# A change to a kernel

A Trainium2 kernel in raw Bass. Each change is traced through the code before it is run; then its result is given, and at the end why.

## The inputs

From the reference program:

~~~python
kernel_name = 'mk_dlrm_tower_d1_rec_r8_a99a77'
~~~

The reference program's inputs, by name, type and shape:

~~~text
dense_ctx: float32 [2048, 16]
ids: int32 [2048, 32]
tbl_0: float32 [125000, 64]
tbl_1: float32 [1000, 64]
tbl_2: float32 [1000, 64]
tbl_3: float32 [1000, 64]
tbl_4: float32 [12500, 64]
tbl_5: float32 [1250, 64]
tbl_6: float32 [12500, 64]
tbl_7: float32 [1250, 64]
tbl_8: float32 [1250, 64]
tbl_9: float32 [1000, 64]
tbl_10: float32 [1000, 64]
tbl_11: float32 [125000, 64]
tbl_12: float32 [12500, 64]
tbl_13: float32 [125000, 64]
tbl_14: float32 [12500, 64]
tbl_15: float32 [1000, 64]
tbl_16: float32 [1000, 64]
tbl_17: float32 [12500, 64]
tbl_18: float32 [12500, 64]
tbl_19: float32 [12500, 64]
tbl_20: float32 [1250, 64]
tbl_21: float32 [12500, 64]
tbl_22: float32 [1000, 64]
tbl_23: float32 [1000, 64]
tbl_24: float32 [1250, 64]
tbl_25: float32 [1000, 64]
tbl_26: float32 [1000, 64]
tbl_27: float32 [1000, 64]
tbl_28: float32 [1250, 64]
tbl_29: float32 [1250, 64]
tbl_30: float32 [1250, 64]
tbl_31: float32 [1000, 64]
W_top1: float32 [512, 512]
b_top1: float32 [512]
W_top2: float32 [512, 256]
b_top2: float32 [256]
W_top3: float32 [256, 1]
L0_rec_w: float32 [496, 64, 64]
~~~

## The kernel

This version passes the check below.

~~~python
from contextlib import ExitStack
import concourse.bass as bass
from concourse import mybir
BATCH, FIELDS, EMBED, CTX = 2048, 32, 64, 16
HID1, HID2 = 512, 256
P = 128
TILE = 512
TILES = BATCH // TILE
SUBS = TILE // P
DUOS, QUADS = FIELDS // 2, FIELDS // 4
PART, BLOCK = EMBED // 2, 32
PAIRS = FIELDS * (FIELDS - 1) // 2
KTILES = 4
MLP_STEPS = HID1 // P + HID2 // P + 1
def pair_index(i, j):
    i, j = min(i, j), max(i, j)
    return i * (FIELDS - 1) - i * (i - 1) // 2 + j - i - 1
def order_groups():
    low = []
    for m in range(13, 1, -1):
        low += [(m, q) for q in range(QUADS - 1, m // 2, -1)]
    low += [(m, q) for q in range(QUADS - 1, 0, -1) for m in (1, 0)]
    groups = [("low", low[k:k + 2]) for k in range(0, len(low), 2)]
    for at, q in ((2, 7), (7, 5), (18, 3), (29, 1)):
        groups.insert(at, ("star", (q, q - 1)))
    return groups
GROUPS = order_groups()
NGROUP = len(GROUPS)
SLOTS4 = 4
def star_units(qa, qb):
    a, b = [4 * qa + k for k in range(4)], [4 * qb + k for k in range(4)]
    return [((a[2], (a[0], a[1])), (a[1], (a[0], a[3]))),
            ((b[0], (b[2], b[3])), (b[1], (b[0], b[3]))),
            ((b[2], (b[1], b[3])), (a[3], (a[0], a[2])))]
UNITS = [(g, p) for g in range(NGROUP) for p in range(4 if GROUPS[g][0] == "low" else 3)]
NUNIT = len(UNITS)
FIRST = [min((u for u, (g, _) in enumerate(UNITS) if g == k), default=NUNIT) for k in range(NGROUP + 1)]
ROUNDS = [(t, g) for t in range(TILES) for g in range(NGROUP)]
def unit0(G):
    t, g = divmod(G, NGROUP)
    return NUNIT * t + FIRST[g]
def sources(u):
    g, p = UNITS[u]
    kind, what = GROUPS[g]
    if kind == "low":
        return (what[p % 2][0],)
    return tuple(side[0] // 2 for side in star_units(*what)[p])
def duos_needed(u):
    g, p = UNITS[u]
    kind, what = GROUPS[g]
    if kind == "low":
        m, q = what[p % 2]
        return (m, 2 * q, 2 * q + 1)
    return tuple({f // 2 for s, fs in star_units(*what)[p] for f in (s, *fs)})
def quad_of(u):
    g, p = UNITS[u]
    return GROUPS[g][1][p % 2][1] if GROUPS[g][0] == "low" else None
ALL_UNITS = range(NUNIT)
FIRST_DUO = [min(u for u in ALL_UNITS if m in duos_needed(u)) for m in range(DUOS)]
FIRST_SOURCE = [min(u for u in ALL_UNITS if m in sources(u)) for m in range(DUOS)]
FINAL_DUO = [max(u for u in ALL_UNITS if m in (sources(u) if GROUPS[UNITS[u][0]][0] == "low" else duos_needed(u))) for m in range(DUOS)]
FIRST_QUAD = [min((u for u in ALL_UNITS if quad_of(u) == q), default=-1) for q in range(QUADS)]
FINAL_QUAD = [max((u for u in ALL_UNITS if quad_of(u) == q), default=-1) for q in range(QUADS)]
STARS = [g for g in range(NGROUP) if GROUPS[g][0] == "star"]
STAR_GROUP = {GROUPS[g][1][0]: g for g in STARS}
FINAL_STAR = {q: FIRST[g] + 2 for q, g in STAR_GROUP.items()}
ROUNDS_KT = NGROUP // KTILES
W_PART, W_STAY, W_RING = 8, 5, 3
PARTS_TILE = NGROUP * SLOTS4 // W_PART
PASSING = [(t, k) for t in range(TILES) for k in range(W_STAY, PARTS_TILE)]
MAIN = 3
P_ROUNDS = 4
PAST = 3
E_SLOTS, MIX_SLOTS = 8, 4
Q_SLOTS = 8
G_SLOTS = 6
COMPARED = (13, 12, 11)
CHUNK = 125
TABLE_ROWS = {26: 1000, 27: 1000, 24: 1250, 25: 1000, 22: 1000, 23: 1000}
OH_PAIRS = 4
CHUNKS = {f: n // CHUNK for f, n in TABLE_ROWS.items()}
COMPARED_FIELDS = [2 * m + x for m in COMPARED for x in range(2)]
MOST_CHUNKS = max(CHUNKS.values())
IOTA = {}
for _n in sorted(set(CHUNKS.values())):
    IOTA[_n] = sum(IOTA_N for IOTA_N in IOTA)
OH_STEPS = [(m, k, [x for x in range(2) if k < CHUNKS[2 * m + x]]) for m in COMPARED
            for k in range(max(CHUNKS[2 * m], CHUNKS[2 * m + 1]))]
OH_MADE = [sum(len(OH_STEPS[j][2]) for j in range(i + 1)) for i in range(len(OH_STEPS))]
ARRIVE = (13, 15, 12, 14, 11, *range(10, -1, -1))
def foldable(g):
    return GROUPS[g][0] == "low"
MLP_AT = (6, 10, 14, 18, 22, 26, 30)
V_FOLDS = sorted((t, g - 1) for t in range(1, TILES) for g in MLP_AT if foldable(g - 1))
UNFOLDED = {0: range(24), 1: (11, 27), 2: (11, 27), 3: (11, 27, 30, 31)}
FOLDS = [(t, g) for t, g in ROUNDS if foldable(g) and g not in UNFOLDED[t] and (t, g) not in V_FOLDS]
def z_row(rr, p, x, n, star):
    return 32 * (2 * (p % 2) + x) + 4 * rr + n + (2 if star and p >= 2 else 0)
def w1_rows():
    rows = [0] * (KTILES * P)
    ctx = 0
    for g, (kind, what) in enumerate(GROUPS):
        kt, rr = divmod(g, ROUNDS_KT)
        if kind == "low":
            for p, (m, q) in enumerate(what):
                for x in range(2):
                    for n in range(4):
                        rows[kt * P + z_row(rr, p, x, n, False)] = pair_index(2 * m + x, 4 * q + n)
        else:
            for p, unit in enumerate(star_units(*what)):
                for x, (s, fs) in enumerate(unit):
                    for n, f in enumerate(fs):
                        rows[kt * P + z_row(rr, p, x, n, True)] = pair_index(s, f)
            for x in range(2):
                for n in range(2):
                    rows[kt * P + z_row(rr, 3, x, n, True)] = PAIRS + ctx
                    ctx += 1
    return rows
DUO_AT = (-9, -7, -5, -3, -1, 1, 3, 5, 7, 9, 11, 13, 15, 17, 19, 21)
def order_events():
    due = {}
    def put(n, event):
        due.setdefault(n, []).append(event)
    for t in range(TILES):
        at, last = {}, 0
        for m in ARRIVE if t == 0 else range(DUOS - 1, -1, -1):
            j = DUOS - 1 - m
            if t == 0:
                n = 0 if m in COMPARED else max(min(FIRST_DUO[m] - 1, unit0(DUO_AT[j] + 1) if j > 12 else NUNIT), 0)
            else:
                n = min(unit0(NGROUP * t + DUO_AT[j]), NUNIT * t + FIRST_DUO[m])
            at[m] = last = max(n, last)
            put(at[m], ("duo", t, m))
        for q in range(QUADS - 1, -1, -1):
            g = STAR_GROUP[q if q % 2 else q + 1]
            put(max(unit0(max(NGROUP * t + g - 2 - q % 2, 0)), at[2 * q], at[2 * q + 1]), ("mix", t, q))
        if t:
            for n, g in enumerate(MLP_AT):
                put(unit0(NGROUP * t + g), ("mlp", t - 1, n))
    ev = []
    for G, (t, g) in enumerate(ROUNDS):
        for u in range(FIRST[g], FIRST[g + 1]):
            ev += due.get(NUNIT * t + u, [])
            ev.append(("unit", t, u))
        ev.append(("end", t, g))
        if G >= PAST:
            pt, pg = ROUNDS[G - PAST]
            ev.append(("reduce", pt, pg))
            if pg % ROUNDS_KT == ROUNDS_KT - 1:
                ev.append(("z", pt, pg // ROUNDS_KT))
    ev += [("reduce", *ROUNDS[-k]) for k in range(PAST, 0, -1)] + [("z", TILES - 1, KTILES - 1)]
    return ev + [("mlp", TILES - 1, n) for n in range(MLP_STEPS)]
EVENTS = order_events()
EVICTED, X_FREE, MIXED, TRANSPOSED, KEPT = {}, {}, {}, {}, {}
_x = 0
for _e in EVENTS:
    if _e[0] in ("duo", "mlp"):
        EVICTED[_e] = len(EVICTED) + 1
        X_FREE[_e] = _x
        if _e[0] == "mlp" or _e[1] or _e[2] not in COMPARED:
            _x = EVICTED[_e]
    if _e[0] == "duo":
        TRANSPOSED[_e[1:]] = len(TRANSPOSED) + 1
        if _e[2] > 1:
            KEPT[_e[1:]] = len(KEPT) + 1
    elif _e[0] == "mix":
        MIXED[_e] = len(MIXED) + 1
GATHERED_DUOS = [_e[1:] for _e in EVENTS if _e[0] == "duo" and (_e[1] or _e[2] not in COMPARED)]
RING = {duo: n for n, duo in enumerate(GATHERED_DUOS)}
DUO_GATHERS = 2 * SUBS
FREE_ROUNDS, FREE_GATHERS, PACE, LEAD = 20, 128, 0.67, 3
PASSES, DUOS_DUE, DUE, NEEDED = 0, 0, [], []
for _kind, _t, _n in EVENTS:
    if _kind == "end":
        DUE.append(PASSES)
        NEEDED.append(DUO_GATHERS * DUOS_DUE)
    DUOS_DUE += _kind == "duo" and (_t, _n) in RING
    PASSES += {"unit": 1, "reduce": 2.3 - ((_t, _n) in FOLDS or (_t, _n) in V_FOLDS), "mlp": 4.2 if _n < MLP_STEPS - 1 else 2.2,
               "duo": 0.8}.get(_kind, 0)
def gathers_before(G):
    folds = len([1 for t, g in FOLDS if FREE_ROUNDS <= NGROUP * t + g < G])
    return max(FREE_GATHERS + int(PACE * (DUE[G] - DUE[FREE_ROUNDS])) - folds, NEEDED[min(G + LEAD, NGROUP * TILES - 1)])
def dlrm_tower(nc, const, spread, ids, ids_c, wsrc, w1, w2, w3, b1, b2, ctx_t, tables, out):
    F32, I32 = mybir.dt.float32, mybir.dt.int32
    ALU, ACT = mybir.AluOpType, mybir.ActivationFunctionType
    LOW, UP = slice(0, EMBED), slice(EMBED, P)
    with ExitStack() as stack:
        def sb(name, shape, dt=F32):
            return stack.enter_context(nc.sbuf_tensor(name, shape, dt))
        def sem(name):
            return stack.enter_context(nc.semaphore(name))
        const_sb = sb("const_sb", [P, const.shape[1]])
        ident = const_sb[:, 0:P]
        sel_duo = const_sb[:, P:P + 62]
        sel_quad = const_sb[:, P + 62:P + 122]
        idx = sb("idx", [P, TILES, FIELDS * SUBS], I32)
        emb = sb("emb", [P, G_SLOTS, SUBS, P])
        e_t = sb("e_t", [P, E_SLOTS + MIX_SLOTS, TILE])
        quad_t = sb("quad_t", [P, Q_SLOTS, 2, TILE])
        w_sb = sb("w_sb", [P, (W_STAY + W_RING) * W_PART, P])
        prod = sb("prod", [P, 8 * P_ROUNDS, TILE])
        z_sb = sb("z_sb", [P, 2, KTILES, TILE])
        h1 = sb("h1", [P, HID1 // P, TILE])
        h2 = sb("h2", [P, HID2 // P, TILE])
        w1_sb = sb("w1_sb", [P, KTILES, HID1])
        w2_sb = sb("w2_sb", [P, HID1 // P, HID2])
        w3_sb = sb("w3_sb", [P, HID2 // P])
        b1_sb = sb("b1_sb", [P, HID1 // P])
        b2_sb = sb("b2_sb", [P, HID2 // P])
        main_ps = stack.enter_context(nc.psum_tensor("main_ps", [P, 2 * MAIN, TILE], F32))
        z_ps = stack.enter_context(nc.psum_tensor("z_ps", [P, TILE], F32))
        x_ps = stack.enter_context(nc.psum_tensor("x_ps", [P, TILE], F32))
        const_in = sem("const_in")
        mlp_in = sem("mlp_in")
        ctx_in = [sem("ctx_in"), sem("ctx_in_last")]
        idx_in = [sem("idx_first"), sem("idx_rest")]
        compare_in = [sem(f"compare_in{m}") for m in COMPARED]
        ids_float = sem("ids_float")
        ids_spread = sem("ids_spread")
        ids_copied = sem("ids_copied")
        table_in = [sem(f"table_in{m}") for m in COMPARED]
        iota_in = sem("iota_in")
        w_in = [sem(f"w_in{k}") for k in range(W_STAY + W_RING)]
        gathered = [sem(f"gathered{s}") for s in range(G_SLOTS)]
        hot_made = sem("hot_made")
        hot_used = sem("hot_used")
        transposed = sem("transposed")
        kept = sem("kept")
        evicted = sem("evicted")
        mixed = sem("mixed")
        mains = sem("mains")
        products = sem("products")
        dma_folded = [sem(f"dma_folded{k}") for k in range(4)]
        v_folded = sem("v_folded")
        reduced = sem("reduced")
        z_out = sem("z_out")
        mlp_ps = sem("mlp_ps")
        y_out = sem("y_out")
        block = stack.enter_context(nc.Block())
        def e_slot(m):
            return (DUOS - 1 - m) % E_SLOTS
        def e_duo(m):
            return e_t[:, e_slot(m), :]
        def two_of_e(first, second):
            flat = e_t[:, :, :].rearrange("p s n -> p (s n)")
            return bass.AP(e_t, TILE * first, [list(flat.ap[0]), [TILE * (second - first), 2], [1, TILE]])
        def star_operand(qa, qb, p):
            if p == 0:
                return two_of_e(e_slot(2 * qa), E_SLOTS)
            if p == 1:
                return two_of_e(e_slot(2 * qb + 1), E_SLOTS + 1)
            return two_of_e(E_SLOTS + 2, E_SLOTS + 3)
        def quad_slot(t, q):
            return ((QUADS - 1) * t + QUADS - 1 - q) % Q_SLOTS
        def mlp_bank(t, n):
            return main_ps[:, n, :] if t == TILES - 1 and n < 2 * MAIN else x_ps[:, :]
        def duo_bank(t, m):
            if t or m not in COMPARED:
                return x_ps[:, :]
            i = COMPARED.index(m)
            return main_ps[:, 2 * MAIN - 2 + i, :] if i < 2 else z_ps[:, :]
        def prod_tile(G, p, x):
            return 8 * (G % P_ROUNDS) + 2 * p + x
        z_flat = z_sb[:, :, :, :].rearrange("p a k n -> p (a k n)")
        h1_flat, h2_flat = h1[:, :, :].rearrange("p k n -> p (k n)"), h2[:, :, :].rearrange("p k n -> p (k n)")
        homes = {26: (h1_flat, 0), 27: (h1_flat, 512), 25: (h1_flat, 1024), 22: (h1_flat, 1536), 23: (h2_flat, 0),
                 24: (z_flat, TILE * len(COMPARED_FIELDS))}
        def table(f):
            home, at = homes[f]
            return home[0:CHUNK, at:at + EMBED * CHUNKS[f]]
        def compared_ids(f):
            i = COMPARED_FIELDS.index(f)
            return z_flat[:, TILE * i:TILE * i + TILE] if i < 2 else z_flat[:, TILE * i:TILE * i + TILE].bitcast(I32)
        ids_int, ids_f = e_t[0:2, E_SLOTS, :].bitcast(I32), e_t[0:2, E_SLOTS + 1, :]
        spread_sb = e_t[0:2, E_SLOTS + 2, 0:2 * P]
        def hot(i, x):
            return prod[0:CHUNK, 8 * (P_ROUNDS - 1) + 2 * (i % OH_PAIRS) + x, :]
        @block.gpsimd
        def _(pool):
            pool.wait_ge(idx_in[0], 16)
            pool.nop(nofuse=True)
            def gather(n, k):
                t, m = GATHERED_DUOS[n]
                if k == 0 and t and GATHERED_DUOS[n - 1][0] == 0:
                    pool.wait_ge(idx_in[1], 16)
                    pool.nop(nofuse=True)
                if k == 0 and n >= G_SLOTS:
                    pool.wait_ge(transposed, TRANSPOSED[GATHERED_DUOS[n - G_SLOTS]])
                    pool.nop(nofuse=True)
                odd, s = divmod(k, SUBS)
                f = 2 * m + odd
                pool.indirect_dma_start(
                    out=emb[:, n % G_SLOTS, s, odd * EMBED:(odd + 1) * EMBED], out_offset=None,
                    in_=tables[f], in_offset=bass.IndirectOffsetOnAxis(
                        ap=idx[:, t, f * SUBS + s:f * SUBS + s + 1], axis=0),
                ).then_inc(gathered[n % G_SLOTS], 16)
            def fold(t, g):
                n = FOLDS.index((t, g))
                s = prod_tile(NGROUP * t + g, 0, 0)
                pool.wait_ge(products, unit0(NGROUP * t + g + 1))
                pool.nop(nofuse=True)
                pool.dma_start(prod[:, s:s + 4, :].rearrange("p a n -> p (a n)"), prod[:, s + 4:s + 8, :].rearrange("p a n -> p (a n)"),
                               accum_op=ALU.add).then_inc(dma_folded[n % 4], 16)
            todo = [(n, k) for n in range(len(GATHERED_DUOS)) for k in range(DUO_GATHERS)]
            total, seen = len(todo), 0
            for kind, t, n in EVENTS:
                if kind == "duo" and (t, n) in RING:
                    while todo and todo[0][0] <= RING[t, n]:
                        gather(*todo.pop(0))
                    seen = RING[t, n] + 1
                elif kind == "end":
                    room = len([k for k in todo if k[0] < seen + G_SLOTS])
                    if NGROUP * t + n >= FREE_ROUNDS:
                        room = min(room, gathers_before(NGROUP * t + n) - (total - len(todo)))
                    for _ in range(room):
                        gather(*todo.pop(0))
                    if (t, n) in FOLDS:
                        fold(t, n)
            for s in range(G_SLOTS):
                pool.wait_ge(gathered[s], 16 * DUO_GATHERS * len([n for n in range(len(GATHERED_DUOS)) if n % G_SLOTS == s]))
        @block.sync
        def _(sp):
            def load_part(k, place):
                sp.dma_start(w_sb[:, W_PART * place:W_PART * place + W_PART, :], wsrc[:, W_PART * k:W_PART * k + W_PART, :])\
                  .then_inc(w_in[place], 16)
            def load_passing(n):
                if n >= W_RING:
                    t, k = PASSING[n - W_RING]
                    sp.wait_ge(mains, unit0(NGROUP * t + 2 * k + 2))
                load_part(PASSING[n][1], W_STAY + n % W_RING)
            def load_ids(i):
                at = TILE * COMPARED_FIELDS.index(2 * COMPARED[i])
                sp.dma_start(z_flat[:, at:at + 2 * TILE].bitcast(I32), ids_c[i:i + 1, :].partition_broadcast(P)).then_inc(compare_in[i], 16)
            def load_tables(i):
                for f in (2 * COMPARED[i], 2 * COMPARED[i] + 1):
                    sp.dma_start(table(f), tables[f].rearrange("(p k) e -> p (k e)", p=CHUNK)).then_inc(table_in[i], 16)
            sp.dma_start(idx[:, 0, :], ids[:, 0, :]).then_inc(idx_in[0], 16)
            sp.dma_start(ids_int, ids_c[0:1, :].rearrange("o (x n) -> (o x) n", x=2)).then_inc(compare_in[0], 16)
            sp.dma_start(spread_sb, spread).then_inc(compare_in[0], 16)
            sp.dma_start(const_sb[:, P + 122:], const[:, P + 122:]).then_inc(iota_in, 16)
            load_tables(0)
            load_ids(1)
            sp.dma_start(const_sb[:, 0:P + 122], const[:, 0:P + 122]).then_inc(const_in, 16)
            load_tables(1)
            load_ids(2)
            load_part(0, 0)
            load_tables(2)
            sp.wait_ge(gathered[0], 16 * DUO_GATHERS)
            for k in range(1, W_STAY):
                load_part(k, k)
            for n in range(W_RING):
                load_passing(n)
            sp.dma_start(idx[:, 1:, :], ids[:, 1:, :]).then_inc(idx_in[1], 16)
            for dst, src in ((w1_sb, w1), (w2_sb, w2)):
                sp.dma_start(dst[:, :, :], src).then_inc(mlp_in, 16)
            for dst, src in ((w3_sb, w3), (b1_sb, b1), (b2_sb, b2)):
                sp.dma_start(dst[:, :], src).then_inc(mlp_in, 16)
            for kind, t, n in EVENTS:
                if kind == "end":
                    if n % 2 and n // 2 >= W_STAY and PASSING.index((t, n // 2)) + W_RING < len(PASSING):
                        load_passing(PASSING.index((t, n // 2)) + W_RING)
                elif kind == "z":
                    for i, g in enumerate(STARS):
                        kt, rr = divmod(g, ROUNDS_KT)
                        if kt != n:
                            continue
                        sp.wait_ge(z_out, KTILES * t + n + 1)
                        for x in range(2):
                            row, f = z_row(rr, 3, x, 0, True), 4 * i + 2 * x
                            sp.dma_start(z_sb[row:row + 2, t % 2, n, :], ctx_t[f:f + 2, t * TILE:(t + 1) * TILE]).then_inc(ctx_in[n == KTILES - 1], 16)
                elif kind == "mlp" and n == MLP_STEPS - 1:
                    sp.wait_ge(evicted, EVICTED["mlp", t, n])
                    sp.dma_start(out[:, t * TILE:(t + 1) * TILE], h1[0:1, 0, :]).then_inc(y_out, 16)
            sp.wait_ge(y_out, 16 * TILES)
        @block.tensor
        def _(pe):
            def transpose_duo(t, m):
                n = RING[t, m]
                pe.wait_ge(gathered[n % G_SLOTS], 16 * DUO_GATHERS * (n // G_SLOTS + 1))
                if n == 0:
                    pe.wait_ge(const_in, 16)
                if X_FREE["duo", t, m]:
                    pe.wait_ge(evicted, X_FREE["duo", t, m])
                for s in range(SUBS):
                    last = nc.tensor.transpose(x_ps[:, s * P:(s + 1) * P], emb[:, n % G_SLOTS, s, :], ident)
                last.then_inc(transposed, 1)
            def spread_ids():
                pe.wait_ge(compare_in[0], 2 * 16)
                pe.wait_ge(ids_float, 1)
                for i in range(2):
                    nc.tensor.matmul(main_ps[:, i, :], spread_sb[:, P * i:P * i + P], ids_f, start=True, stop=True).then_inc(ids_spread, 1)
            def select_duo(m):
                pe.wait_ge(table_in[COMPARED.index(m)], 2 * 16)
                bank = duo_bank(0, m)
                mine = [i for i, step in enumerate(OH_STEPS) if step[0] == m]
                for i in mine:
                    _, k, xs = OH_STEPS[i]
                    pe.wait_ge(hot_made, OH_MADE[i])
                    for x in xs:
                        f = 2 * m + x
                        last = nc.tensor.matmul(bank[EMBED * x:EMBED * x + EMBED, :], table(f)[:, EMBED * k:EMBED * k + EMBED], hot(i, x),
                                                start=(k == 0), stop=(k == CHUNKS[f] - 1))
                    last.then_inc(hot_used, 1)
                pe.wait_ge(hot_used, mine[-1] + 1)
                pe.nop(nofuse=True).then_inc(transposed, 1)
            def main_products(t, u):
                n = NUNIT * t + u
                g, p = UNITS[u]
                for d in range(DUOS - 1, -1, -1):
                    if FIRST_SOURCE[d] == u:
                        if d > 1:
                            pe.wait_ge(kept, KEPT[t, d])
                        else:
                            pe.wait_ge(evicted, EVICTED["duo", t, d])
                if g % 2 == 0 and p == 0:
                    if g // 2 < W_STAY:
                        pe.wait_ge(w_in[g // 2], 16)
                    else:
                        i = PASSING.index((t, g // 2))
                        pe.wait_ge(w_in[W_STAY + i % W_RING], 16 * (i // W_RING + 1))
                if n == 0:
                    pe.wait_ge(ids_copied, 2)
                if n >= MAIN:
                    pe.wait_ge(products, n - MAIN + 1)
                elif n == MAIN - 1:
                    pe.wait_ge(evicted, max(EVICTED["duo", 0, m] for m in COMPARED[:2]))
                slot, w = 2 * (n % MAIN), SLOTS4 * g + p
                if g // 2 >= W_STAY:
                    place = W_STAY + PASSING.index((t, g // 2)) % W_RING
                    w = W_PART * place + SLOTS4 * (g % 2) + p
                kind, what = GROUPS[g]
                if kind == "low":
                    low = up = what[p % 2][0]
                else:
                    low, up = (side[0] // 2 for side in star_units(*what)[p])
                nc.tensor.matmul(main_ps[:, slot, :], w_sb[LOW, w, :], e_duo(low)[LOW, :], start=True, stop=True)
                nc.tensor.matmul(main_ps[:, slot + 1, :], w_sb[UP, w, :], e_duo(up)[UP, :], start=True, stop=True).then_inc(mains, 1)
            def reduce_round(t, g):
                G = NGROUP * t + g
                kt, rr = divmod(g, ROUNDS_KT)
                if rr == 0 and KTILES * t + kt > 0:
                    pe.wait_ge(z_out, KTILES * t + kt)
                elif rr == 0:
                    pe.wait_ge(evicted, EVICTED["duo", 0, COMPARED[2]])
                pe.wait_ge(products, unit0(G + 1))
                star = GROUPS[g][0] == "star"
                if (t, g) in V_FOLDS:
                    pe.wait_ge(v_folded, V_FOLDS.index((t, g)) + 1)
                    units = 2
                elif (t, g) in FOLDS:
                    n = FOLDS.index((t, g))
                    pe.wait_ge(dma_folded[n % 4], 16 * (n // 4 + 1))
                    units = 2
                else:
                    units = 3 if star else 4
                for p in range(units):
                    if star:
                        s = 2 * rr + (p >= 2)
                        lhs = sel_duo[:, 30 - 2 * s:62 - 2 * s]
                    else:
                        lhs = sel_quad[:, 28 - 4 * rr:60 - 4 * rr]
                    for x in range(2):
                        q = 2 * (p % 2) + x
                        last = nc.tensor.matmul(z_ps[32 * q:32 * q + 32, :], lhs, prod[:, prod_tile(G, p, x), :], start=(rr == 0 and p < 2),
                                                stop=(rr == ROUNDS_KT - 1 and p + 2 >= units))
                last.then_inc(reduced, 1)
            def mlp(t, n):
                bank = mlp_bank(t, n)
                if t == 0 and n == 0:
                    pe.wait_ge(mlp_in, 5 * 16)
                pe.wait_ge(evicted, EVICTED["mlp", t, 0] - 1 if t == TILES - 1 and n else X_FREE["mlp", t, n])
                if t == TILES - 1:
                    pe.wait_ge(products, NUNIT * TILES)
                if n == MLP_STEPS - 1:
                    for k in range(HID2 // P):
                        pe.wait_ge(evicted, EVICTED["mlp", t, HID1 // P + k])
                        for c in range(SUBS):
                            last = nc.tensor.matmul(bank[32 * c:32 * c + 1, 0:P], w3_sb[:, k:k + 1], h2[:, k, P * c:P * c + P],
                                                    start=(k == 0), stop=(k == HID2 // P - 1))
                    last.then_inc(mlp_ps, 1)
                    return
                for k in range(KTILES):
                    if n < HID1 // P:
                        if n == 0 and k in (0, KTILES - 1):
                            pe.wait_ge(z_out, KTILES * (t + 1) - (k == 0))
                            rows = len([g for g in STARS if (g // ROUNDS_KT == KTILES - 1) == (k == KTILES - 1)])
                            pe.wait_ge(ctx_in[k == KTILES - 1], 16 * 2 * rows * (t + 1))
                        lhs, rhs, dst = w1_sb[:, k, n * P:(n + 1) * P], z_sb[:, t % 2, k, :], bank
                    else:
                        m = n - HID1 // P
                        if m == 0:
                            pe.wait_ge(evicted, EVICTED["mlp", t, k])
                        lhs, rhs, dst = w2_sb[:, k, m * P:(m + 1) * P], h1[:, k, :], bank
                    last = nc.tensor.matmul(dst, lhs, rhs, start=(k == 0), stop=(k == KTILES - 1))
                last.then_inc(mlp_ps, 1)
            spread_ids()
            for kind, t, n in EVENTS:
                if kind == "duo" and (t, n) in RING:
                    transpose_duo(t, n)
                elif kind == "duo":
                    select_duo(n)
                elif kind == "unit":
                    main_products(t, n)
                elif kind == "reduce":
                    reduce_round(t, n)
                elif kind == "mlp":
                    mlp(t, n)
        @block.vector
        def _(dve):
            def compare_duo(m):
                if m == COMPARED[0]:
                    dve.wait_ge(iota_in, 16)
                if m == COMPARED[0]:
                    dve.wait_ge(ids_copied, 2)
                else:
                    dve.wait_ge(compare_in[COMPARED.index(m)], 16)
                for i, (d, k, xs) in enumerate(OH_STEPS):
                    if d != m:
                        continue
                    if i >= OH_PAIRS:
                        dve.wait_ge(hot_used, i - OH_PAIRS + 1)
                    for x in xs:
                        f = 2 * m + x
                        at = P + 122 + IOTA[CHUNKS[f]] + k
                        nc.vector.tensor_scalar(hot(i, x), compared_ids(f)[0:CHUNK, :], const_sb[0:CHUNK, at:at + 1], None, ALU.is_equal)\
                          .then_inc(hot_made, 1)
            def product(t, u):
                n = NUNIT * t + u
                g, p = UNITS[u]
                G = NGROUP * t + g
                kind, what = GROUPS[g]
                dve.wait_ge(mains, n + 1)
                if p == 0 and G >= P_ROUNDS:
                    dve.wait_ge(reduced, G - P_ROUNDS + 1)
                elif p == 0 and G == P_ROUNDS - 1:
                    dve.wait_ge(hot_used, len(OH_STEPS))
                if kind == "star":
                    if p == 0:
                        dve.wait_ge(mixed, MIXED["mix", t, what[1]])
                    e_q = star_operand(*what, p)
                else:
                    q = what[p % 2][1]
                    if FIRST_QUAD[q] == u:
                        dve.wait_ge(evicted, max(EVICTED["duo", t, 2 * q], EVICTED["duo", t, 2 * q + 1]))
                    e_q = quad_t[:, quad_slot(t, q), p // 2:p // 2 + 1, :].to_broadcast([P, 2, TILE])
                slot, s = 2 * (n % MAIN), prod_tile(G, p, 0)
                nc.vector.tensor_tensor(prod[:, s:s + 2, :], main_ps[:, slot:slot + 2, :], e_q, ALU.mult).then_inc(products, 1)
                if (t, g) in V_FOLDS and p == 3:
                    dve.wait_ge(products, n + 1)
                    s = prod_tile(G, 0, 0)
                    nc.vector.tensor_tensor(prod[:, s:s + 4, :], prod[:, s:s + 4, :], prod[:, s + 4:s + 8, :], ALU.add).then_inc(v_folded, 1)
            dve.wait_ge(compare_in[0], 2 * 16)
            nc.vector.tensor_copy(ids_f, ids_int).then_inc(ids_float, 1)
            for kind, t, n in EVENTS:
                if kind == "duo" and (t, n) not in RING:
                    compare_duo(n)
                elif kind == "unit":
                    product(t, n)
        @block.scalar
        def _(act):
            def keep_duo(t, m):
                act.wait_ge(transposed, TRANSPOSED[t, m])
                if DUOS - 1 - m >= E_SLOTS:
                    act.wait_ge(products, NUNIT * t + FINAL_DUO[m + E_SLOTS] + 1)
                elif t:
                    act.wait_ge(products, NUNIT * (t - 1) + FINAL_DUO[m - E_SLOTS] + 1)
                bank = duo_bank(t, m)
                last = nc.scalar.activation(e_duo(m), bank, ACT.Copy)
                q = m // 2
                if m > 1:
                    last.then_inc(kept, 1)
                    gone, r = divmod((QUADS - 1) * t + QUADS - 1 - q - Q_SLOTS, QUADS - 1)
                    if gone >= 0 and m % 2:
                        act.wait_ge(products, NUNIT * gone + FINAL_QUAD[QUADS - 1 - r] + 1)
                    for h in range(2):
                        for x in range(2):
                            rows, to = EMBED * x + PART * h, EMBED * (m % 2) + BLOCK * x
                            last = nc.scalar.activation(quad_t[to:to + BLOCK, quad_slot(t, q), h, :], bank[rows:rows + PART, :], ACT.Copy)
                last.then_inc(evicted, 1)
            def mix_quad(t, q):
                first, pair = q % 2 == 1, q if q % 2 else q + 1
                act.wait_ge(evicted, max(EVICTED["duo", t, 2 * q], EVICTED["duo", t, 2 * q + 1]))
                if pair < QUADS - 1:
                    act.wait_ge(products, NUNIT * t + FINAL_STAR[pair + 2] + 1)
                elif t:
                    act.wait_ge(products, NUNIT * (t - 1) + FINAL_STAR[1] + 1)
                a, b = e_duo(2 * q), e_duo(2 * q + 1)
                one, other = (0, 3) if first else (1, 2)
                one, other = e_t[:, E_SLOTS + one, :], e_t[:, E_SLOTS + other, :]
                nc.scalar.activation(one[LOW, :], a[LOW, :], ACT.Copy)
                nc.scalar.activation(one[UP, :], b[UP, :], ACT.Copy)
                if first:
                    nc.scalar.activation(other[LOW, :], a[LOW, :], ACT.Copy)
                    last = nc.scalar.activation(other[UP, :], b[LOW, :], ACT.Copy)
                else:
                    nc.scalar.activation(other[LOW, :], a[UP, :], ACT.Copy)
                    last = nc.scalar.activation(other[UP, :], b[UP, :], ACT.Copy)
                last.then_inc(mixed, 1)
            def z_tile(t, kt):
                act.wait_ge(reduced, NGROUP * t + ROUNDS_KT * (kt + 1))
                if kt == 0 and t > 1:
                    act.wait_ge(mlp_ps, MLP_STEPS * (t - 2) + HID1 // P)
                nc.scalar.activation(z_sb[:, t % 2, kt, :], z_ps[:, :], ACT.Copy).then_inc(z_out, 1)
            def mlp(t, n):
                if t == 0 and n == 0:
                    act.wait_ge(mlp_in, 5 * 16)
                if t > 0 and n == 0:
                    act.wait_ge(y_out, 16 * t)
                act.wait_ge(mlp_ps, MLP_STEPS * t + n + 1)
                bank = mlp_bank(t, n)
                if n < HID1 // P:
                    ins = nc.scalar.activation(h1[:, n, :], bank, ACT.Relu, bias=b1_sb[:, n:n + 1])
                elif n < MLP_STEPS - 1:
                    m = n - HID1 // P
                    ins = nc.scalar.activation(h2[:, m, :], bank, ACT.Relu, bias=b2_sb[:, m:m + 1])
                else:
                    for c in range(SUBS):
                        ins = nc.scalar.activation(h1[0:1, 0, P * c:P * c + P], bank[32 * c:32 * c + 1, 0:P], ACT.Copy)
                ins.then_inc(evicted, 1)
            for i in range(2):
                act.wait_ge(ids_spread, i + 1)
                nc.scalar.activation(compared_ids(COMPARED_FIELDS[i]), main_ps[:, i, :], ACT.Copy).then_inc(ids_copied, 1)
            for kind, t, n in EVENTS:
                if kind == "duo":
                    keep_duo(t, n)
                elif kind == "mix":
                    mix_quad(t, n)
                elif kind == "z":
                    z_tile(t, n)
                elif kind == "mlp":
                    mlp(t, n)
def kernel(**inputs):
    import numpy as np
    import concourse.bacc as bacc
    from concourse.bass_utils import run_bass_kernel_spmd
    nc = bacc.Bacc("TRN2", target_bir_lowering=False, num_devices=1)
    a = {k: np.asarray(v) for k, v in inputs.items()}
    const = np.zeros((P, P + 122 + sum(IOTA_N for IOTA_N in IOTA)), np.float32)
    const[:, :P] = np.eye(P, dtype=np.float32)
    const[:EMBED, P + 30] = 1
    const[EMBED:, P + 31] = 1
    for n in range(4):
        const[BLOCK * n:BLOCK * n + BLOCK, P + 62 + 28 + n] = 1
    for n, at in IOTA.items():
        const[:, P + 122 + at:P + 122 + at + n] = np.arange(P)[:, None] * n + np.arange(n)
    pair = a["L0_rec_w"]
    def between(s, f):
        return pair[pair_index(s, f)] if s < f else pair[pair_index(s, f)].T
    w = np.zeros((P, NGROUP * SLOTS4, P), np.float32)
    for u, (g, p) in enumerate(UNITS):
        kind, what = GROUPS[g]
        if kind == "low":
            (m, q), h = what[p % 2], PART * (p // 2)
            for x in range(2):
                for n in range(4):
                    w[EMBED * x:EMBED * x + EMBED, SLOTS4 * g + p, BLOCK * n:BLOCK * n + BLOCK] = between(2 * m + x, 4 * q + n)[:, h:h + PART]
        else:
            for x, (s, fs) in enumerate(star_units(*what)[p]):
                for n, f in enumerate(fs):
                    w[EMBED * x:EMBED * x + EMBED, SLOTS4 * g + p, EMBED * n:EMBED * n + EMBED] = between(s, f)
    arrays = {
        "const": const,
        "ids": a["ids"].reshape(TILES, SUBS, P, FIELDS).transpose(2, 0, 3, 1).reshape(P, TILES, FIELDS * SUBS),
        "spread": np.repeat(np.eye(2, dtype=np.float32), P, axis=1),
        "ids_c": np.stack([a["ids"][:TILE, 2 * m:2 * m + 2].T.reshape(2 * TILE) for m in COMPARED]),
        "w": w,
        "w1": a["W_top1"][w1_rows()].reshape(KTILES, P, HID1).transpose(1, 0, 2),
        "w2": a["W_top2"].reshape(HID1 // P, P, HID2).transpose(1, 0, 2),
        "w3": a["W_top3"].reshape(HID2 // P, P).T,
        "b1": a["b_top1"].reshape(HID1 // P, P).T,
        "b2": a["b_top2"].reshape(HID2 // P, P).T,
        "ctx": a["dense_ctx"].T,
    }
    for f in range(FIELDS):
        arrays[f"tbl_{f}"] = a[f"tbl_{f}"]
    arrays = {f"in_{k}": np.ascontiguousarray(v) for k, v in arrays.items()}
    ap = {k: nc.dram_tensor(k, v.shape, mybir.dt.from_np(v.dtype), kind="ExternalInput").ap()
          for k, v in arrays.items()}
    out = nc.dram_tensor("out_y", (1, BATCH), mybir.dt.float32, kind="ExternalOutput").ap()
    dlrm_tower(nc, ap["in_const"], ap["in_spread"], ap["in_ids"], ap["in_ids_c"], ap["in_w"], ap["in_w1"], ap["in_w2"], ap["in_w3"], ap["in_b1"],
               ap["in_b2"], ap["in_ctx"], [ap[f"in_tbl_{f}"] for f in range(FIELDS)], out)
    r = run_bass_kernel_spmd(nc, [arrays], core_ids=[0])
    return r.results[0]["out_y"].reshape(BATCH, 1)
~~~

## The check

Each version is built for the chip and then run in the instruction-level simulator with its race detector on. The run must end, and the outputs must be finite and agree with the reference within bounds. A version can fail by a data race, a semaphore race, a deadlock, NaN or inf, wrong values, a read of memory that it has not written, or a refusal by the build. The simulator fills memory that was never written with NaN and refuses most reads of bytes that still belong to an earlier tile.

## Change 1, to the kernel above

~~~diff
--- before.py
+++ after.py
@@ -92,7 +92,9 @@
     return GROUPS[g][0] == "low"
 MLP_AT = (6, 10, 14, 18, 22, 26, 30)
 V_FOLDS = sorted((t, g - 1) for t in range(1, TILES) for g in MLP_AT if foldable(g - 1))
-UNFOLDED = {0: range(24), 1: (11, 27), 2: (11, 27), 3: (11, 27, 30, 31)}
+END_FOLDS = [(TILES - 1, NGROUP - 2), (TILES - 1, NGROUP - 1)]
+V_FOLDS += END_FOLDS
+UNFOLDED = {0: range(24), 1: (11, 27), 2: (11, 27), 3: (11,)}
 FOLDS = [(t, g) for t, g in ROUNDS if foldable(g) and g not in UNFOLDED[t] and (t, g) not in V_FOLDS]
 def z_row(rr, p, x, n, star):
     return 32 * (2 * (p % 2) + x) + 4 * rr + n + (2 if star and p >= 2 else 0)
@@ -148,6 +150,7 @@
             ev.append(("reduce", pt, pg))
             if pg % ROUNDS_KT == ROUNDS_KT - 1:
                 ev.append(("z", pt, pg // ROUNDS_KT))
+    ev += [("early", TILES - 1, n) for n in range(HID1 // P)]
     ev += [("reduce", *ROUNDS[-k]) for k in range(PAST, 0, -1)] + [("z", TILES - 1, KTILES - 1)]
     return ev + [("mlp", TILES - 1, n) for n in range(MLP_STEPS)]
 EVENTS = order_events()
@@ -232,6 +235,7 @@
         products = sem("products")
         dma_folded = [sem(f"dma_folded{k}") for k in range(4)]
         v_folded = sem("v_folded")
+        v_half = sem("v_half")
         reduced = sem("reduced")
         z_out = sem("z_out")
         mlp_ps = sem("mlp_ps")
@@ -253,7 +257,7 @@
         def quad_slot(t, q):
             return ((QUADS - 1) * t + QUADS - 1 - q) % Q_SLOTS
         def mlp_bank(t, n):
-            return main_ps[:, n, :] if t == TILES - 1 and n < 2 * MAIN else x_ps[:, :]
+            return main_ps[:, (n + 2) % (2 * MAIN), :] if t == TILES - 1 and n < 2 * MAIN else x_ps[:, :]
         def duo_bank(t, m):
             if t or m not in COMPARED:
                 return x_ps[:, :]
@@ -370,6 +374,8 @@
                             sp.dma_start(z_sb[row:row + 2, t % 2, n, :], ctx_t[f:f + 2, t * TILE:(t + 1) * TILE]).then_inc(ctx_in[n == KTILES - 1], 16)
                 elif kind == "mlp" and n == MLP_STEPS - 1:
                     sp.wait_ge(evicted, EVICTED["mlp", t, n])
+                    if t == TILES - 1:
+                        sp.wait_ge(v_half, 1 + SUBS // 2)
                     sp.dma_start(out[:, t * TILE:(t + 1) * TILE], h1[0:1, 0, :]).then_inc(y_out, 16)
             sp.wait_ge(y_out, 16 * TILES)
         @block.tensor
@@ -464,6 +470,14 @@
                         last = nc.tensor.matmul(z_ps[32 * q:32 * q + 32, :], lhs, prod[:, prod_tile(G, p, x), :], start=(rr == 0 and p < 2),
                                                 stop=(rr == ROUNDS_KT - 1 and p + 2 >= units))
                 last.then_inc(reduced, 1)
+            def early(t, n):
+                pe.wait_ge(products, NUNIT * TILES - 2 + n // 2)
+                if n == 0:
+                    pe.wait_ge(z_out, KTILES * t + KTILES - 1)
+                    rows = len([g for g in STARS if g // ROUNDS_KT < KTILES - 1])
+                    pe.wait_ge(ctx_in[0], 16 * 2 * rows * (t + 1))
+                for k in range(KTILES - 1):
+                    nc.tensor.matmul(mlp_bank(t, n), w1_sb[:, k, n * P:(n + 1) * P], z_sb[:, t % 2, k, :], start=(k == 0), stop=False)
             def mlp(t, n):
                 bank = mlp_bank(t, n)
                 if t == 0 and n == 0:
@@ -475,11 +489,13 @@
                     for k in range(HID2 // P):
                         pe.wait_ge(evicted, EVICTED["mlp", t, HID1 // P + k])
                         for c in range(SUBS):
+                            if t == TILES - 1 and k and c == SUBS // 2:
+                                pe.wait_ge(v_half, 1)
                             last = nc.tensor.matmul(bank[32 * c:32 * c + 1, 0:P], w3_sb[:, k:k + 1], h2[:, k, P * c:P * c + P],
                                                     start=(k == 0), stop=(k == HID2 // P - 1))
                     last.then_inc(mlp_ps, 1)
                     return
-                for k in range(KTILES):
+                for k in range(KTILES - 1 if t == TILES - 1 and n < HID1 // P else 0, KTILES):
                     if n < HID1 // P:
                         if n == 0 and k in (0, KTILES - 1):
                             pe.wait_ge(z_out, KTILES * (t + 1) - (k == 0))
@@ -503,6 +519,8 @@
                     main_products(t, n)
                 elif kind == "reduce":
                     reduce_round(t, n)
+                elif kind == "early":
+                    early(t, n)
                 elif kind == "mlp":
                     mlp(t, n)
         @block.vector
@@ -545,10 +563,20 @@
                     e_q = quad_t[:, quad_slot(t, q), p // 2:p // 2 + 1, :].to_broadcast([P, 2, TILE])
                 slot, s = 2 * (n % MAIN), prod_tile(G, p, 0)
                 nc.vector.tensor_tensor(prod[:, s:s + 2, :], main_ps[:, slot:slot + 2, :], e_q, ALU.mult).then_inc(products, 1)
-                if (t, g) in V_FOLDS and p == 3:
-                    dve.wait_ge(products, n + 1)
-                    s = prod_tile(G, 0, 0)
-                    nc.vector.tensor_tensor(prod[:, s:s + 4, :], prod[:, s:s + 4, :], prod[:, s + 4:s + 8, :], ALU.add).then_inc(v_folded, 1)
+                if (t, g) in V_FOLDS and (t, g) not in END_FOLDS and p == 3:
+                    fold(t, g)
+            def fold(t, g):
+                dve.wait_ge(products, unit0(NGROUP * t + g + 1))
+                s = prod_tile(NGROUP * t + g, 0, 0)
+                nc.vector.tensor_tensor(prod[:, s:s + 4, :], prod[:, s:s + 4, :], prod[:, s + 4:s + 8, :], ALU.add).then_inc(v_folded, 1)
+            def half_end():
+                t, m = TILES - 1, HID2 // P - 1
+                dve.wait_ge(mlp_ps, MLP_STEPS * t + MLP_STEPS - 1)
+                nc.vector.tensor_scalar(h2[:, m, TILE // 2:], mlp_bank(t, HID1 // P + m)[:, TILE // 2:], b2_sb[:, m:m + 1], 0.0, ALU.add, ALU.max)\
+                  .then_inc(v_half, 1)
+                dve.wait_ge(mlp_ps, MLP_STEPS * t + MLP_STEPS)
+                for c in range(SUBS // 2, SUBS):
+                    nc.vector.tensor_copy(h1[0:1, 0, P * c:P * c + P], x_ps[32 * c:32 * c + 1, 0:P]).then_inc(v_half, 1)
             dve.wait_ge(compare_in[0], 2 * 16)
             nc.vector.tensor_copy(ids_f, ids_int).then_inc(ids_float, 1)
             for kind, t, n in EVENTS:
@@ -556,6 +584,9 @@
                     compare_duo(n)
                 elif kind == "unit":
                     product(t, n)
+            for t, g in END_FOLDS:
+                fold(t, g)
+            half_end()
         @block.scalar
         def _(act):
             def keep_duo(t, m):
@@ -612,9 +643,10 @@
                     ins = nc.scalar.activation(h1[:, n, :], bank, ACT.Relu, bias=b1_sb[:, n:n + 1])
                 elif n < MLP_STEPS - 1:
                     m = n - HID1 // P
-                    ins = nc.scalar.activation(h2[:, m, :], bank, ACT.Relu, bias=b2_sb[:, m:m + 1])
+                    rows = slice(0, TILE // 2 if t == TILES - 1 and m else TILE)
+                    ins = nc.scalar.activation(h2[:, m, rows], bank[:, rows], ACT.Relu, bias=b2_sb[:, m:m + 1])
                 else:
-                    for c in range(SUBS):
+                    for c in range(SUBS // 2 if t == TILES - 1 else SUBS):
                         ins = nc.scalar.activation(h1[0:1, 0, P * c:P * c + P], bank[32 * c:32 * c + 1, 0:P], ACT.Copy)
                 ins.then_inc(evicted, 1)
             for i in range(2):
~~~

### Trace

1. Hunks in order.
- a. `END_FOLDS` adds (3,30) and (3,31) to `V_FOLDS`; `UNFOLDED[3]` becomes (11,), so (3,27) joins `FOLDS`. Touches `v_folded`, `dma_folded`, `prod`.
- b. Four `"early"` events before the last three `"reduce"` events.
- c. New semaphore `v_half`.
- d. `mlp_bank` for t=3 becomes `main_ps[:, (n+2)%6, :]`.
- e. SP waits `v_half >= 3` before the last output DMA.
- f. PE `early`: k=0..2 of layer 1 into `mlp_bank(3, n)`; waits on `products`, `z_out`, `ctx_in[0]`.
- g. PE waits `v_half >= 1` in the last layer; layer 1 of t=3 runs only k=3.
- h. DVE `fold`, `half_end`; reads `main_ps`, `x_ps`, writes `h2`, `h1`.
- i. ACT evicts only columns 0:256 of `h2[:, 1]` and c=0,1 of the output for t=3.

2. Counts. For m=13..2 the number of q values is 7-m//2: 1,1,2,2,3,3,4,4,5,5,6,6, total 42. The m in (1,0) part adds 14. That is 56 pairs, 28 low groups, plus 4 stars at 2, 7, 18, 29: NGROUP=32, ROUNDS_KT=8. NUNIT=28·4+4·3=124, so `NUNIT * TILES`=496. MLP_STEPS=7.

3. Folds (a). g-1 runs over 5,9,13,17,21,25,29; 29 is a star, so 6 per tile and 18 for t=1..3. The end folds take indices 18 and 19. DVE runs them after its event loop, so `v_folded` reaches 19 then 20, which `pe.wait_ge(v_folded, V_FOLDS.index((t, g)) + 1)` expects. `fold(3,30)` waits `products >= unit0(127)`=372+120=492. `fold(3,31)` waits `unit0(128)`: divmod gives t=4, g=0, so 496. In-loop `fold` waits `unit0(G+1)`, equal to the old `n + 1` at p=3. Slots: G=126 uses `prod` 16..23, G=127 uses 24..31, both fully written by low groups. (3,27) is low; Pool waits `products >= unit0(124)`, and `reduce_round` waits `dma_folded[n % 4]`. Slot reuse by G=127 waits `reduced >= 124`, which follows that reduce. The folds hold.

4. Does `early` overwrite banks still being read (d, f)? Units use slot `2 * (n % MAIN)`: n=493 banks 2,3; n=494 banks 4,5; n=495 banks 0,1. `early` n=0,1 write banks 2,3 after `products >= 494`, which covers unit 493. n=2,3 write banks 4,5 after `products >= 495`, covering unit 494. Unit 495 reads banks 0,1, untouched by `early`. No overlap here.

5. `early` inputs. `z_out >= 12+4-1`=15 needs z(3,2), emitted after reduce (3,23) at G=122, ahead in every queue. STARS//8 = 0,0,2,3, so rows=3 and `ctx_in[0] >= 16·2·3·4`=384, the same value the old k=0 wait used. SP issues those DMAs at z events kt=0 and kt=2, earlier in its stream. `w1_sb` was waited for at mlp(0,0) through `mlp_in`. Every read has a writer and a wait.

6. Accumulation across the gap. `start=(k == 0)` in `early`, then mlp(3,n<4) runs `range(3, 4)` with start False, stop True into the same bank 2+n. The reduces between them write `z_ps`, a separate bank, so no start clears these bits. At n=0, k=3: `z_out >= 16` and `ctx_in[1] >= 16·2·1·4`=128. Sums are complete.

7. Layer 2 banks. n=4 gives (6)%6=bank 0, n=5 bank 1, after `products >= 496`. `pe.wait_ge(evicted, EVICTED["mlp", t, k])` at m=0 orders `h1` reads. n=6 uses `x_ps`, whose last earlier user is covered by `EVICTED["mlp", 3, 0] - 1`. These close.

8. Deadlock? PE order: early, reduce(3,29), (3,30), (3,31), mlp. DVE folds need only `products`. `half_end` waits `mlp_ps >= 27` (after n=5), increments `v_half` to 1; PE waits for it at k=1, c=2, then raises `mlp_ps` to 28; DVE adds 2, SP waits 3 = `1 + SUBS // 2`. All increments come from DVE, whose queue the Trainium skill, "PSUM — Partial Sum Buffer", describes as strict FIFO. No cycle, and each wait value has one meaning.

9. Operands in `half_end`. `tensor_scalar` has one PSUM tensor input [128,256], an fp32 pointer scalar `b2_sb[:, 1:2]` and an immediate, output in SBUF. `b2_sb` is ordered through `mlp_ps`, since PE waited `mlp_in`. The copies start at partitions 64 and 96 of `x_ps` and write partition 0 of `h1`, one partition each, starts at quadrant boundaries. SBUF writes: DVE writes `h2[:, 1, 256:]`, ACT `h2[:, 1, 0:256]`; disjoint. Earlier readers of `h2` (mlp(2,6) on PE) completed before `mlp_ps` 27. DVE writes `h1[0:1, 0, 256:512]` after `mlp_ps >= 28`, after layer 2 read `h1`. PE reads `h2[:, 1, 256:]` after `v_half >= 1`.

10. Who reads bank 1 of `main_ps` after mlp(3,5)? ACT: `act.wait_ge(mlp_ps, MLP_STEPS * t + n + 1)` = 27, then `activation(h2[:, m, rows], bank[:, rows], ...)` reads columns 0:256 on all 128 partitions. DVE: `dve.wait_ge(mlp_ps, MLP_STEPS * t + MLP_STEPS - 1)` = 27, then reads `mlp_bank(t, 5)[:, TILE // 2:]`, columns 256:512, all 128 partitions. A `main_ps` row is 512 fp32 = 2 KiB, one bank, so both halves lie in bank 1 and in all four quadrants. Is there an order between the two? DVE waits on nothing else between `fold(3,31)` and this read, never on `evicted`. ACT never waits on `v_half`. Both are released by the same increment. The Trainium skill, "PSUM — Partial Sum Buffer", states that two engines on one bank and quadrant collide even when both only read and touch disjoint columns, with wrong data and an error status. This pair is an unordered PSUM bank conflict.

11. The final copies. At `mlp_ps >= 28` ACT reads `x_ps[0:1]` and `x_ps[32:33]`, DVE reads `x_ps[64:65]` and `x_ps[96:97]`. Same bank, quadrants 0,1 against 2,3; the same page allows different quadrants of one bank at once. This pair is clean under that rule. The output DMA waits `evicted` and `v_half >= 3`, covering all four pieces of `h1[0:1, 0, :]`.

12. Pacing. `PASSES` and `folds` in `gathers_before` shift slightly for the last rounds; `range(room)` with a negative value is empty, and duo events force due gathers. `"early"` events fall through on Pool, SP, DVE and ACT. Nothing breaks.

13. Weighing. Folds, `early`, accumulation and `v_half` counts close. One fault remains: step 10, ACT and DVE reading bank 1 of `main_ps` in the same quadrants with no semaphore between them, which is unordered on every schedule. It comes near the end, with no earlier fault found. The open point is whether the detector treats a read-against-read bank conflict as a race; the check counts bank conflicts among its races. The forecast is a failure by a PSUM bank conflict.

Verdict before the run: it fails with a data race (chance of passing: 30 in 100).

### Result

The version failed with a data race.

~~~text
PsumBankConflict: PSUM bank conflict (core 0): Activation READ(main_ps) and the earlier DVE READ(main_ps) both use PSUM bank 1, partitions 0-31, and nothing orders them: the earlier instruction is DVE instruction #568 and engine Activation is only synchronized with DVE instructions through #567.
Prior Instruction I-6445 : DVE TensorScalarPtr wait:S[mlp_ps]>=27 out=[dt.float32@h2_set+768:[[1024, 128], [1, 256]]] in=[dt.float32@main_ps_set+768:[[3072, 128], [1, 256]], dt.float32@b2_sb_set+1:[[2, 128], [1, 1]], 0] op0=AluOpType.add reverse0=False op1=AluOpType.max reverse1=False apply_transpose=False is_tensor_scalar_addr=False is_scalar_tensor_tensor=False is_tensor_tensor_scan=False negate_second_output=False  update:S[v_half]++1
Current Instruction I-7173 : ACT Activation wait:S[mlp_ps]>=27 out=[dt.float32@h2_set+512:[[1024, 128], [1, 256]]] in=[dt.float32@main_ps_set+512:[[3072, 128], [1, 256]], dt.float32@b2_sb_set+1:[[2, 128], [1, 1]], 1, 0] func=ActivationFunctionType.Relu  update:S[evicted]++1
~~~

## Trying a fix

Step 10 found this fault. DVE #568 is the I-6445 `tensor_scalar` of `half_end` and I-7173 is ACT's half eviction in `mlp(3, 5)`; both wait `mlp_ps` 27 and read bank 1. Separate banks for the halves cure it without serialising the engines, as another wait would.

~~~diff
--- before.py
+++ after.py
@@ -508,5 +508,10 @@
                             pe.wait_ge(evicted, EVICTED["mlp", t, k])
                         lhs, rhs, dst = w2_sb[:, k, m * P:(m + 1) * P], h1[:, k, :], bank
-                    last = nc.tensor.matmul(dst, lhs, rhs, start=(k == 0), stop=(k == KTILES - 1))
+                    parts = [(dst, rhs)]
+                    if t == TILES - 1 and n == MLP_STEPS - 2:
+                        half = TILE // 2
+                        parts = [(dst[:, :half], rhs[:, :half]), (mlp_bank(t, 0)[:, half:], rhs[:, half:])]
+                    for part, moving in parts:
+                        last = nc.tensor.matmul(part, lhs, moving, start=(k == 0), stop=(k == KTILES - 1))
                 last.then_inc(mlp_ps, 1)
             spread_ids()
@@ -573,5 +578,5 @@
                 t, m = TILES - 1, HID2 // P - 1
                 dve.wait_ge(mlp_ps, MLP_STEPS * t + MLP_STEPS - 1)
-                nc.vector.tensor_scalar(h2[:, m, TILE // 2:], mlp_bank(t, HID1 // P + m)[:, TILE // 2:], b2_sb[:, m:m + 1], 0.0, ALU.add, ALU.max)\
+                nc.vector.tensor_scalar(h2[:, m, TILE // 2:], mlp_bank(t, 0)[:, TILE // 2:], b2_sb[:, m:m + 1], 0.0, ALU.add, ALU.max)\
                   .then_inc(v_half, 1)
                 dve.wait_ge(mlp_ps, MLP_STEPS * t + MLP_STEPS)
~~~

ACT now reads bank 1 and DVE reads bank 2. Bank 2 is free: PE waited for `evicted` of `mlp(3, 0)` before layer 2. Each bank gets its own start and stop, and the single `mlp_ps` increment follows both halves, so the counts stand. The new risk is the split matmul. The final `x_ps` reads, which the first fault hid, use different quadrants and should pass. Chance of passing: 88 in 100.

The patched version passed the check.

The run confirms the patch (not run on a chip): it cures the fault, because the halves lie in banks 1 and 2 and the two engines need no order between them. The change keeps its split eviction and gives up no overlap. The price is two 256-column matmuls in place of one at each of four k steps. The printed code shows no other place to mend: the split `x_ps` copies use different quadrants.

## Why change 1 failed

The rule comes from the Trainium skill, "PSUM — Partial Sum Buffer": two engines must not use one bank and quadrant at once, even when both only read disjoint columns. Before the change ScalarE alone read each layer result, so no order between two readers was needed.

The fault matters on a chip too: that page reports `PSUM_COLLISION`, status 1004 and mostly wrong read data when such reads overlap (not run for this kernel).

The trace in hindsight. Step 10 decided it and holds. The result settles the doubt of step 13: the checker counts a read against a read in one bank and quadrant as a conflict. The trace named no second fault, and the patched version showed none. It keeps the split `x_ps` copies of step 11, so the simulator accepts different quadrants of one bank; on the chip that rests on the PSUM page alone, not run.

To carry over. When a change splits the eviction of a PSUM result between ScalarE and VectorE, work out the bank and 32-partition quadrants each half reads. A split by columns within one bank can collide unless a semaphore orders the two reads, while a split by quadrant or into separate banks is allowed.
